# A change to a kernel

A Trainium2 kernel in Tile for eight cores. Each change is traced through the code before it is run; then its result is given, and at the end why.

## The inputs

From the reference program:

~~~python
kernel_name = 'mk_early_fusion_d1_tok_img256_r4_ef3f9c'
~~~

The reference program's inputs, by name, type and shape, before any split over the cores:

~~~text
x: bfloat16 [64, 64, 64, 1]
txt: bfloat16 [64, 32, 64]
L0_tok_p_w: bfloat16 [32, 3]
L0_tok_p_b: bfloat16 [32]
L0_tok_fw: bfloat16 [4, 2, 32, 32, 12, 12, 2]
L0_tok_w1_w: bfloat16 [4, 32, 32]
L0_tok_w1_b: bfloat16 [4, 32]
L0_tok_w2_w: bfloat16 [4, 32, 32]
L0_tok_w2_b: bfloat16 [4, 32]
L0_tok_q1_w: bfloat16 [4, 32]
L0_tok_q1_b: bfloat16 [4]
L0_tok_q2_w: bfloat16 [1, 4]
L0_tok_q2_b: bfloat16 [1]
L0_ffn_Wg: bfloat16 [64, 8]
L0_ffn_bg: bfloat16 [8]
L0_ffn_bias: bfloat16 [8]
L0_ffn_W1: bfloat16 [8, 64, 128]
L0_ffn_b1: bfloat16 [8, 128]
L0_ffn_W2: bfloat16 [8, 128, 64]
L0_ffn_b2: bfloat16 [8, 64]
~~~

## The kernel

This version passes the check below.

~~~python
import numpy as np
import ml_dtypes
from concourse import mybir, bass
import concourse.tile as tile
BF = mybir.dt.bfloat16
F32 = mybir.dt.float32
F16 = mybir.dt.float16
ACTF = mybir.ActivationFunctionType
ALU = mybir.AluOpType
AX = mybir.AxisListType
SH = ("core_a", "core_b", "hbm")
GROUPS = [list(range(8))]
def input_shard_spec():
    return {"x": (SH, None, None, None), "txt": (SH, None, None)}
def _consts():
    bf = ml_dtypes.bfloat16
    f = {}
    n = np.arange(64)
    kx = np.concatenate([np.arange(12), np.arange(52, 64)])
    ky = np.arange(12)
    phx = 2 * np.pi * np.outer(kx, n) / 64
    phy = 2 * np.pi * np.outer(ky, n) / 64
    cx, sx = np.cos(phx) / 8, np.sin(phx) / 8
    cy, sy = np.cos(phy) / 8, np.sin(phy) / 8
    E = np.zeros((4, 32, 2, 2, 64))
    E[:, :24, 0, 0], E[:, :24, 0, 1] = cx, sx
    E[:, :24, 1, 0], E[:, :24, 1, 1] = -sx, cx
    perm = [(r % 4) * 6 + r // 4 for r in range(24)] + list(range(24, 32))
    f["E"] = E[:, perm].reshape(128, 256)
    w = np.where(ky == 0, 1.0, 2.0)[:, None]
    Cy = np.zeros((4, 16, 2, 2, 2, 2, 32))
    for o in range(2):
        Cy[:, :12, o, 0, :, o, :] = (w * cy).reshape(12, 2, 32)
        Cy[:, 1:12, o, 1, :, o, :] = (-2 * sy[1:]).reshape(11, 2, 32)
        Cy[:, 12, o, 0, :, o, :] = 8.0
    f["Cy"] = Cy.reshape(128, 256)
    Fy = np.zeros((2, 2, 32, 2, 12, 2))
    for o in range(2):
        Fy[:, o, :, 0, :, o] = cy.T.reshape(2, 32, 12)
        Fy[:, o, :, 1, :, o] = -sy.T.reshape(2, 32, 12)
    f["Fy"] = Fy.reshape(128, 48)
    Fx = np.zeros((2, 64, 2, 24, 2, 2))
    for b in range(2):
        Fx[b, :, 0, :, 0, b], Fx[b, :, 0, :, 1, b] = cx.T, -sx.T
        Fx[b, :, 1, :, 0, b], Fx[b, :, 1, :, 1, b] = sx.T, cx.T
    f["Fx"] = Fx.reshape(128, 192)
    F0 = np.zeros((2, 64, 2, 24))
    F0[:, :, 0], F0[:, :, 1] = cx.T, -sx.T
    f["F0"] = F0.reshape(128, 48)
    Y0 = np.zeros((2, 64, 12, 2))
    Y0[0, :, :, 0], Y0[0, :, :, 1] = cy.T, -sy.T
    Y0[1, :, :, 0], Y0[1, :, :, 1] = sy.T, cy.T
    f["Y0"] = Y0.reshape(128, 24)
    names16 = ["E", "Cy", "Fy", "Fx", "F0", "Y0"]
    c16 = np.concatenate([f[k] for k in names16], axis=1).astype(np.float16)
    off16, o = {}, 0
    for k in names16:
        off16[k] = (o, f[k].shape[1])
        o += f[k].shape[1]
    g = {}
    g["I"] = np.eye(128)
    p = np.arange(128)
    mV = np.zeros((2, 32, 2, 2, 2, 2))
    for t in range(2):
        mV[t, :, 0, 0, t, 0] = 1
        mV[t, :, 0, 1, t, 1] = 1
        mV[t, :, 1, 0, t, 1] = 1
        mV[t, :, 1, 1, t, 0] = -1
    g["mV"] = mV.reshape(128, 8)
    g["mY"] = (p[:, None] % 32 == np.arange(32)[None, :])
    mX = np.zeros((128, 2, 32))
    for yh in range(2):
        for y in range(32):
            mX[yh * 32 + y, yh, y] = 1
    g["mX"] = mX.reshape(128, 64)
    So = np.zeros((128, 16, 2, 2, 32))
    for q in range(16):
        for o2 in range(2):
            So[q * 2 + o2, q, :, o2, :] = 1
    g["So"] = So.reshape(128, 2048)
    e0 = np.zeros((128, 128))
    e0[0, 0::32] = 1
    g["e0"] = e0
    U = np.zeros((2, 64, 65))
    for d in range(63):
        U[:, d, d] = 1
        U[:, d, 63] = -1
    U[:, 63, 64] = 1
    g["U"] = U.reshape(128, 65)
    lin = np.linspace(0.0, 1.0, 64)
    GX = np.fft.rfft2(np.broadcast_to(lin[:, None], (64, 64)), norm="ortho")
    GY = np.fft.rfft2(np.broadcast_to(lin[None, :], (64, 64)), norm="ortho")
    rows = np.zeros((5, 24, 12, 2))
    for r, z in ((0, GX), (1, GY)):
        v = np.stack([z[kx][:, :12].real, z[kx][:, :12].imag], -1)
        hi = v.astype(bf).astype(np.float64)
        rows[r] = hi
        rows[r + 2] = v - hi
    rows[4, 0, 0, 0] = 64.0
    rows = rows.reshape(5, 4, 6, 3, 4, 2).transpose(0, 1, 4, 2, 3, 5).reshape(5, 576)
    gxr = np.zeros((5, 512))
    row = np.tile(lin, 8)
    hi = row.astype(bf).astype(np.float64)
    gxr[0], gxr[1] = hi, row - hi
    cg = np.concatenate([rows, gxr, np.full((5, 8), 64.0)], axis=1).astype(bf)
    cs = g.pop("So")[:32].astype(bf)
    namesb = ["I", "mV", "mY", "mX", "e0", "U"]
    cb = np.concatenate([np.asarray(g[k], np.float64) for k in namesb], axis=1).astype(bf)
    offb, o = {}, 0
    for k in namesb:
        offb[k] = (o, g[k].shape[1])
        o += g[k].shape[1]
    gy = lin.reshape(2, 32).T
    gyp = np.tile(gy, (4, 1)).astype(np.float32)
    return c16, off16, cb, offb, cg, cs, gyp
def kernel(tc, ins, outs):
    nc = tc.nc
    c16_np, off16, cb_np, offb, cg_np, cs_np, gy_np = _consts()
    c16_d = nc.inline_tensor(c16_np, name="c16")
    cb_d = nc.inline_tensor(cb_np, name="cbf")
    cg_d = nc.inline_tensor(cg_np, name="cgr")
    cs_d = nc.inline_tensor(cs_np, name="cso")
    gy_d = nc.inline_tensor(gy_np, name="cgy")
    out = outs[0]
    ins = {k: v[tuple(slice(None) for _ in v.shape)] for k, v in ins.items()}
    ET = mybir.EngineType
    from contextlib import ExitStack
    with ExitStack() as es:
        cp = es.enter_context(tc.sbuf_pool(name="cp", bufs=1))
        wp = es.enter_context(tc.sbuf_pool(name="wp", bufs=2))
        qp = es.enter_context(tc.psum_pool(name="qp", bufs=2))
        es1 = es.enter_context(ExitStack())
        gp = es1.enter_context(tc.psum_pool(name="gp", bufs=6))
        cnt = [0]
        def G(shape, dt=F32):
            cnt[0] += 1
            return gp.tile(shape, dt, name=f"g{cnt[0]}", tag="g")
        def QB():
            cnt[0] += 1
            return qp.tile([128, 512], F32, name=f"q{cnt[0]}", tag="Q")
        x_sb = cp.tile([128, 4, 64], BF, name="x_sb")
        nc.sync.dma_start(out=x_sb[:], in_=ins["x"].rearrange("(q b) x y o -> (b x) q (y o)", b=2))
        c16 = cp.tile([128, c16_np.shape[1]], F16, name="c16s")
        nc.scalar.dma_start(out=c16[:], in_=c16_d[:, :])
        warm = cp.tile([1, 1], F32, name="warm")
        nc.vector.memset(warm[:], 0.0)
        nc.scalar.activation(warm[:], warm[:], ACTF.Exp)
        cb = cp.tile([128, cb_np.shape[1]], BF, name="cbs")
        cg = cp.tile([5, cg_np.shape[1]], BF, name="cgs")
        cs = cp.tile([32, cs_np.shape[1]], BF, name="css")
        def C16(k):
            o, n = off16[k]
            return c16[:, o:o + n]
        def CB(k):
            o, n = offb[k]
            return cb[:, o:o + n]
        pw = ins["L0_tok_p_w"]
        pw0b = cp.tile([128, 32, 3], BF, name="pw0b")
        nc.sync.dma_start(out=pw0b[:].rearrange("p i c -> p (i c)"),
                          in_=pw.rearrange("i c -> (i c)").unsqueeze(0).to_broadcast([128, 96]))
        prow = cp.tile([5, 32], BF, name="prow")
        for a in range(2):
            nc.gpsimd.dma_start(out=prow[a * 2:a * 2 + 2], in_=pw[:, 1:3].rearrange("i c -> c i"))
        nc.gpsimd.dma_start(out=prow[4:5], in_=ins["L0_tok_p_b"].unsqueeze(0))
        nc.sync.dma_start(out=cg[:], in_=cg_d[:, :])
        fw = ins["L0_tok_fw"]
        wr = []
        def load_fw(l, behind=None):
            raw = wp.tile([128, 32, 72, 2], BF, name="raw", tag="raw")
            if behind is not None:
                nc.vector.tensor_copy(raw[:, 0, 0, :], behind[:, 0, 0:2])
            for h in range(2):
                for mh in range(2):
                    g0 = (h * 2 + mh) * 32
                    nc.sync.dma_start(
                        out=raw[g0:g0 + 32].rearrange("p o m c -> p o (m c)"),
                        in_=fw[l, h, :, :, mh * 6:(mh + 1) * 6].rearrange("i o x y c -> i o (x y c)"),
                    )
            return raw
        def sort_fw(l, raw):
            w = wp.tile([128, 72, 32, 2], BF, name=f"wr{l}", tag="wr")
            src = raw[:].rearrange("p o m c -> p o (m c)").bitcast(F32).rearrange("p o m -> p m o")
            dst = w[:].rearrange("p m o c -> p m (o c)").bitcast(F32)
            if l == 0:
                nc.vector.tensor_copy(dst[:, 0:38], src[:, 0:38])
                nc.scalar.copy(dst[:, 38:61], src[:, 38:61])
                nc.gpsimd.tensor_copy(dst[:, 61:72], src[:, 61:72])
            else:
                for a in range(0, 72, 12):
                    nc.gpsimd.tensor_copy(dst[:, a:a + 12], src[:, a:a + 12])
            wr.append(w)
        raw0 = load_fw(0)
        w1n = cp.tile([32, 4, 32], BF, name="w1n")
        txt_sb = cp.tile([128, 2, 64], BF, name="txt_sb")
        txt_r = ins["txt"].rearrange("b (q s) d -> (b q) (s d)", s=2)
        nc.gpsimd.dma_start(out=txt_sb[:].rearrange("p s d -> p (s d)"), in_=txt_r)
        nc.gpsimd.dma_start(out=w1n[:], in_=ins["L0_tok_w1_w"].rearrange("l o i -> o l i"))
        nc.gpsimd.dma_start(out=cb[:], in_=cb_d[:, :])
        brow = cp.tile([128, 4, 64], BF, name="brow")
        nc.vector.memset(brow[:].rearrange("p l n -> p (l n)").bitcast(F32), 0.0)
        nc.gpsimd.dma_start(out=brow[0:1, :, 0:32], in_=ins["L0_tok_w1_b"].unsqueeze(0))
        w2n = cp.tile([32, 4, 32], BF, name="w2n")
        nc.gpsimd.dma_start(out=w2n[:], in_=ins["L0_tok_w2_w"].rearrange("l o i -> o l i"))
        w2br = cp.tile([1, 4, 32], BF, name="w2br")
        nc.scalar.dma_start(out=w2br[:], in_=ins["L0_tok_w2_b"].unsqueeze(0))
        pcol = cp.tile([32, 8], BF, name="pcol")
        q1T = cp.tile([32, 4], BF, name="q1T")
        nc.scalar.dma_start(out=q1T[:], in_=ins["L0_tok_q1_w"].rearrange("m i -> i m"))
        nc.scalar.dma_start(out=pcol[:, 0:3], in_=pw[:, :])
        nc.scalar.dma_start(out=pcol[:, 3:4], in_=ins["L0_tok_p_b"].unsqueeze(1))
        P_sb, D_sb = [], []
        for h in range(2):
            p_ = cp.tile([128, 2, 3, 8, 32], BF, name=f"P_sb{h}")
            nc.vector.memset(p_[:].rearrange("p u g j k -> p (u g j k)").bitcast(F32), 0.0)
            P_sb.append(p_)
            d = cp.tile([128, 2, 16, 16, 2], BF, name=f"D_sb{h}")
            nc.gpsimd.memset(d[:].rearrange("p c q k o -> p (c q k o)").bitcast(F32), 0.0)
            D_sb.append(d)
        Xbd = [cp.tile([128, 4, 18, 4, 8], BF, name=f"Xbd{h}") for h in range(2)]
        nc.vector.memset(Xbd[0][:].rearrange("p q n g j -> p (q n g j)").bitcast(F32), 0.0)
        nc.gpsimd.memset(Xbd[1][:].rearrange("p q n g j -> p (q n g j)").bitcast(F32), 0.0)
        load = [0.0, 0.0]
        def pick(n):
            a, d = load[0] + 60 + 0.833 * n, load[1] + 75 + 1.04 * n
            if a <= d:
                load[0] = a
                return 0
            load[1] = d
            return 1
        def ev(o, i, n, relu=False):
            if pick(n) == 0:
                if relu:
                    nc.scalar.activation(o, i, ACTF.Relu)
                else:
                    nc.scalar.copy(o, i)
            elif relu:
                nc.vector.tensor_scalar(o, i, 0.0, None, op0=ALU.max)
            else:
                nc.vector.tensor_copy(o, i)
        L0w = cp.tile([128, 24, 32], BF, name="L0w")
        nc.vector.tensor_tensor(
            L0w[:], C16("Y0").unsqueeze(2).to_broadcast([128, 24, 32]),
            pw0b[:, :, 0].unsqueeze(1).to_broadcast([128, 24, 32]), op=ALU.mult)
        t0 = [G([128, 96]) for _ in range(2)]
        for bp in range(4):
            for b2 in range(2):
                for ri in range(2):
                    nc.tensor.matmul(
                        t0[b2][ri * 64:ri * 64 + 64, bp * 24:bp * 24 + 24],
                        x_sb[b2 * 64:b2 * 64 + 64, bp, :],
                        C16("F0")[b2 * 64:b2 * 64 + 64, ri * 24:ri * 24 + 24],
                        start=True, stop=True)
        T0 = cp.tile([128, 24, 4, 2], BF, name="T0")
        for b2 in range(2):
            (nc.scalar.copy if b2 else nc.vector.tensor_copy)(
                T0[:, :, :, b2], t0[b2][:].rearrange("p (q k) -> p k q", k=24))
        X_sb = [[cp.tile([128, 4, 144], BF, name=f"X_sb{i}{h}") for h in range(2)] for i in range(2)]
        hps = [G([128, 288]) for _ in range(4)]
        for q in range(4):
            for g in range(4):
                nc.tensor.matmul(
                    hps[q][g * 32:g * 32 + 32, :], prow[:, :],
                    cg[0:5, (g * 4 + q) * 36:(g * 4 + q) * 36 + 36].unsqueeze(2).to_broadcast([5, 36, 8]),
                    start=True, stop=True, tile_position=(0, g * 32))
        for q in range(4):
            for g3 in range(3):
                for c in range(2):
                    for g in range(4):
                        ky = g3 * 4 + q
                        o = hps[q][g * 32:g * 32 + 32, :].rearrange(
                            "p (k y c b) -> p k y c b", k=6, y=3, c=2)[:, :, g3, c, :]
                        nc.tensor.matmul(
                            o, L0w[:, ky * 2 + c, :],
                            T0[:, g * 6:g * 6 + 6].rearrange("p k q b -> p k (q b)"),
                            start=False, stop=True, skip_group_check=True)
        def spread(i, h):
            for g in range(4):
                o = Xbd[h][g * 32:g * 32 + 32, :, :, g].rearrange("p q n j -> p (q n) j").bitcast(F32)
                s_ = X_sb[i][h][g * 32:g * 32 + 32].rearrange("p q (n j) -> p (q n) j", j=8).bitcast(F32)
                if g % 2:
                    nc.scalar.copy(o, s_)
                    load[0] += 330
                else:
                    nc.vector.tensor_copy(o, s_)
                    load[1] += 220
        for h in range(2):
            for q in range(4):
                ev(X_sb[0][h][:, q].rearrange("p (n b) -> p n b", b=4),
                   hps[q][:].rearrange("p (n b) -> p n b", b=8)[:, :, h * 4:h * 4 + 4], 144)
            spread(0, h)
        nc.gpsimd.dma_start(out=pcol[:, 4:8], in_=ins["L0_tok_w2_b"].rearrange("l i -> i l"))
        nc.gpsimd.dma_start(out=cs[:], in_=cs_d[:, :])
        q1b = cp.tile([128, 1], BF, name="q1b")
        q2p = cp.tile([128, 1], BF, name="q2p")
        nc.gpsimd.dma_start(out=q1b[:], in_=ins["L0_tok_q1_b"].unsqueeze(1).to_broadcast([4, 32]))
        nc.gpsimd.dma_start(out=q2p[:], in_=ins["L0_tok_q2_w"].rearrange("o m -> m o").to_broadcast([4, 32]))
        q2b = cp.tile([128, 1], BF, name="q2b")
        nc.gpsimd.dma_start(out=q2b[:], in_=ins["L0_tok_q2_b"].unsqueeze(0).to_broadcast([128, 1]))
        gyp = cp.tile([128, 2], F32, name="gyp")
        nc.gpsimd.dma_start(out=gyp[:], in_=gy_d[:, :])
        raws = {}
        def load_after(l):
            raws[l] = load_fw(l, X_sb[0][0])
        w1e = cp.tile([32, 4, 2, 32, 2], BF, name="w1e")
        for t in range(2):
            nc.vector.tensor_copy(w1e[:, :, t], w1n[:].unsqueeze(3).to_broadcast([32, 4, 32, 2]))
        w2e = cp.tile([32, 4, 4, 32], BF, name="w2e")
        V = cp.tile([128, 4, 2, 4, 32], BF, name="V")
        def prep_V():
            vps = G([128, 4, 32])
            for l in range(4):
                nc.tensor.matmul(vps[:, l], w1e[:, l].rearrange("p t o c -> p (t o c)"), CB("I")[0:32, 0:32], start=True, stop=True)
            for l in range(4):
                nc.vector.tensor_tensor(
                    V[:, l].rearrange("p a b o -> p (a b) o"), vps[:, l].unsqueeze(1).to_broadcast([128, 8, 32]),
                    CB("mV").unsqueeze(2).to_broadcast([128, 8, 32]), op=ALU.mult)
        W2T = cp.tile([128, 4, 32], BF, name="W2T")
        lA = []
        A_sb = cp.tile([32, 16], BF, name="A_sb")
        Abc = cp.tile([128, 16, 16], BF, name="Abc")
        Q = [None, None]
        qbias = cp.tile([128, 2], F32, name="qbias")
        q2blk = cp.tile([128, 32], BF, name="q2blk")
        q2pf = cp.tile([128, 2], F32, name="q2pf")
        def prep_w2():
            for l in range(4):
                nc.vector.tensor_copy(w2e[:, l], w2n[:, l].unsqueeze(1).to_broadcast([32, 4, 32]))
            w2ps = G([128, 4, 32])
            for l in range(4):
                nc.tensor.matmul(w2ps[:, l], w2e[:, l].rearrange("p r c -> p (r c)"), CB("I")[0:32, 0:32], start=True, stop=True)
            nc.scalar.copy(W2T[:], w2ps[:])
        def prep_A():
            aps = G([32, 16])
            for l in range(4):
                nc.tensor.matmul(aps[:, l * 4:l * 4 + 4], w2n[:, l], q1T[:], start=True, stop=True)
            nc.vector.tensor_copy(A_sb[:], aps[:])
            abc = G([128, 16, 16])
            for q in range(16):
                nc.tensor.matmul(abc[:, q], cs[:, q * 128:q * 128 + 128], A_sb[:], start=True, stop=True)
            nc.scalar.copy(Abc[:], abc[:])
        def make_lA(l):
            t = cp.tile([128, 16, 4, 32], BF, name=f"lA{l}")
            for q in range(0, 16, 4):
                nc.gpsimd.tensor_tensor(
                    t[:, q:q + 4],
                    Abc[:, q:q + 4, l * 4:l * 4 + 4].unsqueeze(3).to_broadcast([128, 4, 4, 32]),
                    CB("mY").unsqueeze(1).unsqueeze(1).to_broadcast([128, 4, 4, 32]), op=ALU.mult)
            lA.append(t)
        gxl = cp.tile([2, 128], BF, name="gxl")
        lX = cp.tile([64, 2, 4, 32], BF, name="lX")
        xT = cp.tile([64, 512], BF, name="xT")
        def prep_Q():
            q1e = cp.tile([32, 4, 32], BF, name="q1e")
            nc.vector.tensor_copy(q1e[:], q1T[:].unsqueeze(2).to_broadcast([32, 4, 32]))
            pw1d = cp.tile([32, 2], BF, name="pw1d")
            nc.vector.tensor_copy(pw1d[:], pcol[:, 1:2].to_broadcast([32, 2]))
            pw0e = cp.tile([32, 64], BF, name="pw0e")
            nc.vector.tensor_copy(pw0e[:], pcol[:, 0:1].to_broadcast([32, 64]))
            nc.vector.tensor_copy(q2pf[:, 0:1], q2p[:])
            nc.vector.tensor_copy(q2pf[:, 1:2], q2b[:])
            nc.vector.tensor_scalar(q2blk[:], CB("mY"), q2pf[:, 0:1], None, op0=ALU.mult)
            q1ef = q1e[:].rearrange("p m y -> p (m y)")
            xtp = G([64, 512], BF)
            for bp in range(4):
                nc.tensor.transpose(xtp[:, bp * 128:bp * 128 + 128], x_sb[:, bp, :], CB("I"))
            nc.scalar.copy(xT[:], xtp[:])
            sm = G([128, 256])
            nc.tensor.matmul(sm[:, 0:8], q1ef, pcol[:], start=True, stop=True)
            nc.tensor.matmul(sm[0:64, 8:12], pw0e[:], q1T[:], start=True, stop=True)
            nc.tensor.matmul(sm[0:2, 128:256], pw1d[:], q1ef, start=True, stop=True)
            bt = cp.tile([128, 12], F32, name="bt")
            nc.vector.tensor_copy(bt[:, 0:8], sm[:, 0:8])
            nc.vector.tensor_copy(bt[0:64, 8:12], sm[0:64, 8:12])
            nc.vector.tensor_copy(gxl[:], sm[0:2, 128:256])
            cst = cp.tile([128, 1], F32, name="cst")
            nc.vector.reduce_sum(cst[:], bt[:, 3:8], axis=AX.X)
            for m in range(4):
                nc.vector.tensor_scalar(lX[:, :, m], CB("mX")[0:64].rearrange("p (h y) -> p h y", h=2), bt[0:64, 8 + m:9 + m], None, op0=ALU.mult)
            nc.vector.tensor_tensor(cst[:], cst[:], q1b[:], op=ALU.add)
            nc.vector.tensor_scalar(qbias[:], gyp[:], bt[:, 2:3], cst[:], op0=ALU.mult, op1=ALU.add)
        def init_Q():
            for yh in range(2):
                Q[yh] = QB()
                nc.tensor.matmul(Q[yh][:], gxl[:], cg[0:2, 576:1088], start=True, stop=True, skip_group_check=True)
                nc.tensor.matmul(Q[yh][:], lX[:, yh].rearrange("p m y -> p (m y)"), xT[:], start=False, stop=True, skip_group_check=True)
        NT = 6
        h_all = cp.tile([128, NT, 64], F32, name="h_all")
        f_all = cp.tile([128, NT, 64], F32, name="f_all")
        pwc = cp.tile([128, 8], F32, name="pwc")
        nc.gpsimd.memset(pwc[:], -0.5)
        qT = cp.tile([128, NT, 128], BF, name="qT")
        Vt = {}
        Kt = {}
        def stats(src, n, nm):
            bs = wp.tile([128, n, 6], F32, name=nm + "bs", tag=nm + "bs")
            mv = wp.tile([128, n, 2], F32, name=nm + "mv", tag=nm + "mv")
            for i in range(n):
                nc.vector.bn_stats(bs[:, i], src[:, i])
            for i in range(n):
                nc.vector.bn_aggr(mv[:, i], bs[:, i])
            return mv
        def scale(src, n, nm):
            mv = stats(src, n, nm)
            var = mv[:, :, 1]
            ta = wp.tile([128, n], F32, name=nm + "ta", tag=nm + "ta")
            nc.vector.tensor_scalar(ta[:], var, 1e-5, 1e-24, op0=ALU.add, op1=ALU.mult)
            v64 = wp.tile([128, n], F32, name=nm + "v6", tag=nm + "v6")
            nc.vector.tensor_scalar(v64[:], var, 64.0, None, op0=ALU.mult)
            nc.vector.tensor_tensor(ta[:], v64[:], ta[:], op=ALU.max)
            sc = wp.tile([128, n], F32, name=nm + "sc", tag=nm + "sc")
            nc.gpsimd.tensor_tensor(sc[:], ta[:], pwc[:, 0:n], op=ALU.pow)
            return mv, v64, sc
        def keys(mv, v64, sc, t0_, n, nm, PT):
            mine = cp.tile([128, 2 * n, 64], BF, name=nm + "mine")
            f = f_all[:, t0_:t0_ + n]
            for i in range(n):
                nc.vector.tensor_scalar(mine[:, i], h_all[:, t0_ + i], mv[:, i, 0:1], sc[:, i:i + 1], op0=ALU.subtract, op1=ALU.mult)
            nc.vector.memset(mine[:, 0:n, 63:64], 1.0)
            kp = PT()
            for i in range(n // 2):
                nc.tensor.matmul(kp[:, i * 128:i * 128 + 128], mine[:, 2 * i:2 * i + 2].rearrange("p a d -> p (a d)"), CB("I"), start=True, stop=True)
            for i in range(n):
                nc.vector.tensor_scalar(f[:, i], h_all[:, t0_ + i], mv[:, i, 0:1], sc[:, i:i + 1], op0=ALU.subtract, op1=ALU.mult)
            nc.scalar.copy(mine[:, n:2 * n].rearrange("p a d -> p (a d)"), kp[:, 0:n * 64])
            evt = cp.tile([128, 8, 2 * n * 64], BF, name=nm + "ev")
            with tc.collective(replica_groups=GROUPS, shared_outs=[evt[:]], sems=1) as cc:
                (recv,) = cc.sems
                k = cc.remote_dma_broadcast_einops(
                    evt[:], mine[:].rearrange("p a d -> p (a d)"), remote_sem=recv, repeat="R p f -> S p R f")
                cc.wait_inc(recv, k, acquire=[evt[:]])
            qd = wp.tile([128, n, 2, 64], BF, name=nm + "qd", tag=nm + "qd")
            mx = wp.tile([128, n], F32, name=nm + "mx", tag=nm + "mx")
            nc.vector.tensor_tensor(mx[:], v64[:], sc[:], op=ALU.mult)
            nc.vector.scalar_tensor_tensor(mx[:], mx[:], -1.0, sc[:], op0=ALU.mult, op1=ALU.mult)
            for a in range(2):
                nc.vector.tensor_tensor(qd[:, :, a, 0:63], f[:, :, 0:63],
                                        f[:, :, 63:64].to_broadcast([128, n, 63]), op=ALU.subtract)
            nc.vector.tensor_copy(qd[:, :, :, 63], mx[:].unsqueeze(2).to_broadcast([128, n, 2]))
            qps = PT()
            for i in range(n):
                nc.tensor.matmul(qps[:, i * 128:i * 128 + 128], qd[:, i].rearrange("p a d -> p (a d)"), CB("I"), start=True, stop=True)
            nc.scalar.copy(qT[:, t0_:t0_ + n].rearrange("p t q -> p (t q)"), qps[:, 0:n * 128])
            for r in range(8):
                for i in range(n // 2):
                    pr = t0_ // 2 + i
                    Kt[(r, pr)] = evt[:, r, n * 64 + i * 128:n * 64 + i * 128 + 128]
                    for a in range(2):
                        Vt[(r, pr, a)] = evt[:, r, (2 * i + a) * 64:(2 * i + a) * 64 + 64]
        S = [{}, {}]
        RS = {}
        def q1_acc(l, q0, n, h=None):
            for q in range(q0, q0 + n):
                for yh in range(2):
                    o = Q[yh][:] if h is None else Q[yh][:, h * 256:h * 256 + 256]
                    i = RS[l][yh * 64:yh * 64 + 64, q]
                    nc.tensor.matmul(
                        o, lA[l][yh * 64:yh * 64 + 64, q].rearrange("p m y -> p (m y)"),
                        i.rearrange("p h n -> p (h n)") if h is None else i[:, h],
                        start=False, stop=True, skip_group_check=True)
        def mix(l, h):
            pp = [G([128, 2, 24, 8]) for _ in range(3)]
            for g3 in range(3):
                for u in range(2):
                    for k6 in range(6):
                        for t in range(2):
                            q = 2 * u + t
                            nc.tensor.matmul(
                                pp[g3][t * 64:t * 64 + 64, u, k6 * 4:k6 * 4 + 4].rearrange("p g j -> p (g j)"),
                                wr[l][:, k6 * 12 + g3 * 4 + q].rearrange("p o c -> p (o c)"),
                                Xbd[h][:, q, k6 * 3 + g3].rearrange("p g j -> p (g j)"),
                                start=True, stop=True)
                ev(P_sb[h][:, :, g3, :, 0:24].rearrange("p u j k -> p u k j"), pp[g3][:], 384)
        def st1(l, h):
            dps = [G([128, 512]) for _ in range(2)]
            for kk in range(6):
                g3, u = kk // 2, kk % 2
                for c in range(2):
                    nc.tensor.matmul(
                        dps[kk // 3][:, (kk % 3) * 128:(kk % 3) * 128 + 128],
                        P_sb[h][:, u, g3, c * 4:c * 4 + 4].rearrange("p j k -> p (j k)"),
                        V[:, l, c].rearrange("p a o -> p (a o)"),
                        start=(c == 0), stop=(c == 1))
            nc.tensor.matmul(dps[1][:, 384:448], CB("e0"), brow[:, l], start=True, stop=True)
            for t in range(2):
                nk = 6 + t
                o = D_sb[h][:].rearrange("p c q k o -> p (c q) k o")[:, :, t * 6:t * 6 + nk, :].rearrange(
                    "p n k o -> p k n o")
                ev(o, dps[t][:, 0:nk * 64].rearrange("p (k n o) -> p k n o", n=32, o=2), nk * 64)
        def st2(l, h):
            S[h]["T"] = T_sb = wp.tile([128, 2, 4, 4, 64], BF, name="T_sb", tag="T_sb")
            tps = [G([128, 2, 4, 64]) for _ in range(4)]
            for og in range(4):
                for c in range(2):
                    for bq in range(4):
                        nc.tensor.matmul(
                            tps[bq][:, :, og, :],
                            D_sb[h][bq * 32:bq * 32 + 32, c, og * 4:og * 4 + 4].rearrange("p q k o -> p (q k o)"),
                            C16("E")[bq * 32:bq * 32 + 32, c * 128:c * 128 + 128],
                            start=(c == 0), stop=(c == 1))
            for bq in range(4):
                ev(T_sb[:].rearrange("p r g b x -> p (r g) b x")[:, :, bq, :],
                   tps[bq][:].rearrange("p r g x -> p (r g) x"), 512)
        def st3(l, h, ogp):
            if ogp == 0 and h == 0:
                RS[l] = wp.tile([128, 16, 2, 256], BF, name="r_sb", tag="r_sb")
            r_sb, T_sb = RS[l], S[h]["T"]
            rps = [G([128, 512]) for _ in range(4)]
            for ri in range(2):
                for q in range(4):
                    nc.tensor.matmul(
                        rps[q][:],
                        C16("Cy")[q * 32:q * 32 + 32, ri * 128:ri * 128 + 128],
                        T_sb[q * 32:q * 32 + 32, ri, ogp * 2:ogp * 2 + 2].rearrange("p g b x -> p (g b x)"),
                        start=(ri == 0), stop=(ri == 1))
            for q in range(4):
                ev(r_sb[:, ogp * 8:ogp * 8 + 8, h].rearrange("p (g q) n -> p q g n", q=4)[:, q],
                   rps[q][:].rearrange("p (g n) -> p g n", g=2), 512, relu=True)
        def f1(l, h, bl):
            r_sb = RS[l]
            if bl == 0:
                S[h]["T2"] = wp.tile([128, 2, 24, 32], BF, name="T2", tag="T2")
            for g in range(2):
                t2 = G([128, 24, 16])
                for q in range(8):
                    nc.tensor.matmul(
                        t2[:, :, q * 2:q * 2 + 2], r_sb[:, g * 8 + q, h, bl * 128:bl * 128 + 128],
                        C16("Fy"), start=True, stop=True)
                ev(S[h]["T2"][:, bl, :, g * 16:g * 16 + 16], t2[:], 384)
        def f2(l, h):
            T2 = S[h]["T2"]
            S[h]["R"] = R = wp.tile([128, 24, 3, 2, 4], BF, name="R", tag="R")
            for bl in range(2):
                rp = G([128, 24, 3, 4])
                for g3 in range(3):
                    for ri in range(2):
                        nc.tensor.matmul(
                            rp[:, :, g3, :],
                            T2[:, bl, ri * 12 + g3 * 4:ri * 12 + g3 * 4 + 4].rearrange("p k c -> p (k c)"),
                            C16("Fx")[:, ri * 96:ri * 96 + 96],
                            start=(ri == 0), stop=(ri == 1))
                ev(R[:].rearrange("p k y c b -> p (k y c) b")[:, :, bl * 2:bl * 2 + 2],
                   rp[:].rearrange("p k y (c b) -> p (k y c) b", c=2), 288)
        def w2(l, h):
            R = S[h]["R"]
            hps = [G([128, 144]) for _ in range(4)]
            for g in range(4):
                for q in range(4):
                    nc.tensor.matmul(
                        hps[q][g * 32:g * 32 + 32, :], W2T[q * 32:q * 32 + 32, l],
                        R[q * 32:q * 32 + 32, g * 6:g * 6 + 6].rearrange("p k y c b -> p (k y c b)"),
                        start=True, stop=True, tile_position=(q * 32, g * 32))
            nc.tensor.matmul(hps[0][0:32, 0:4], w2br[0:1, l], cg[0:1, 1088:1092], start=False, stop=True,
                             tile_position=(0, 0), skip_group_check=True)
            for q in range(4):
                nc.vector.tensor_tensor(X_sb[(l + 1) % 2][h][:, q], hps[q][:], X_sb[l % 2][h][:, q], op=ALU.add)
                load[1] += 230
            spread((l + 1) % 2, h)
        nc.vector.tensor_copy(h_all[:, 0:2], txt_sb[:])
        kt = scale(h_all, 2, "kt")
        QL = [(l, q) for l in range(3) for q in range(16)]
        def qpairs(n):
            for _ in range(n):
                if QL:
                    q1_acc(*QL.pop(0), 1)
        with tc.manual_schedule(engines={ET.PE, ET.Pool, ET.DVE, ET.Activation}):
            load_after(1)
            sort_fw(0, raw0)
            mix(0, 0)
            prep_V()
            st1(0, 0)
            prep_w2()
            sort_fw(1, raws[1])
            raws[2] = load_fw(2)
            st2(0, 0)
            prep_A()
            make_lA(0)
            st3(0, 0, 0)
            for slot in range(1, 9):
                h = (slot - 1) % 2
                l = (slot - 1) // 2
                h2 = 1 - h
                l2 = slot // 2
                st3(l, h, 1)
                if l2 < 4:
                    mix(l2, h2)
                if l < 3:
                    f1(l, h, 0)
                if l2 < 4:
                    st1(l2, h2)
                if l < 3:
                    f1(l, h, 1)
                if slot == 1:
                    prep_Q()
                if slot == 3:
                    keys(*kt, 0, 2, "kt", lambda: G([128, 512]))
                if slot == 7:
                    q1_acc(3, 0, 10, 0)
                if slot > 2:
                    qpairs(2)
                if l2 < 4:
                    st2(l2, h2)
                if l < 3:
                    f2(l, h)
                if slot > 1:
                    qpairs(3)
                if slot == 7:
                    q1_acc(3, 10, 6, 0)
                if l < 3:
                    w2(l, h)
                if l2 < 4:
                    st3(l2, h2, 0)
                if slot == 1:
                    init_Q()
                else:
                    qpairs(3)
                if slot == 7:
                    q1_acc(3, 0, 8, 1)
                if slot == 8:
                    q1_acc(3, 8, 8, 1)
                if slot % 2 == 1 and l < 2:
                    sort_fw(l + 2, raws[l + 2])
                    if l + 3 < 4:
                        raws[l + 3] = load_fw(l + 3)
                if slot % 2 == 0 and l < 3:
                    make_lA(l + 1)
        W1s = cp.tile([128, 4, 128], BF, name="W1s")
        W1v = ins["L0_ffn_W1"].rearrange("(j a) d e -> a d j e", a=2)
        for a in range(2):
            nc.sync.dma_start(out=W1s[a * 64:a * 64 + 64], in_=W1v[a])
        W2s = cp.tile([128, 8, 64], BF, name="W2s")
        nc.sync.dma_start(out=W2s[:], in_=ins["L0_ffn_W2"].rearrange("e h d -> h e d"))
        b1n = cp.tile([8, 128], BF, name="b1n")
        nc.sync.dma_start(out=b1n[:], in_=ins["L0_ffn_b1"])
        b1p = G([128, 8])
        nc.tensor.matmul(b1p[:], b1n[:], CB("I")[0:8, 0:8], start=True, stop=True)
        b1T = cp.tile([128, 8], F32, name="b1T")
        nc.vector.tensor_copy(b1T[:], b1p[:])
        b2r = cp.tile([1, 8, 64], BF, name="b2r")
        nc.sync.dma_start(out=b2r[:], in_=ins["L0_ffn_b2"].unsqueeze(0))
        one = cp.tile([1, 128], BF, name="one")
        nc.vector.memset(one[:], 1.0)
        Wgs = cp.tile([64, 8], BF, name="Wgs")
        nc.sync.dma_start(out=Wgs[:], in_=ins["L0_ffn_Wg"])
        gb = cp.tile([128, 2, 8], BF, name="gb")
        nc.sync.dma_start(out=gb[:, 0], in_=ins["L0_ffn_bg"].unsqueeze(0).to_broadcast([128, 8]))
        nc.sync.dma_start(out=gb[:, 1], in_=ins["L0_ffn_bias"].unsqueeze(0).to_broadcast([128, 8]))
        gbs = cp.tile([128, 8], F32, name="gbs")
        nc.vector.tensor_tensor(gbs[:], gb[:, 0], gb[:, 1], op=ALU.add)
        zrow = cp.tile([1, 128], BF, name="zrow")
        nc.vector.memset(zrow[:], 0.0)
        es1.close()
        sp = es.enter_context(tc.psum_pool(name="sp", bufs=2))
        ap = es.enter_context(tc.psum_pool(name="ap", bufs=1))
        att = ap.tile([128, 2, 512], F32, name="att")
        ATT = [att[:, 0, 0:256], att[:, 1, 0:256], att[:, 0, 256:512]]
        def scores(blk, prs2):
            s = sp.tile([128, 2, 512], F32, name="s", tag="s")
            for k, (r, p) in enumerate(prs2):
                for a in range(2):
                    nc.tensor.matmul(
                        s[:, a, k * 256:k * 256 + 256], Kt[(r, p)][a * 64:a * 64 + 64, :],
                        qT[a * 64:a * 64 + 64, blk * 2:blk * 2 + 2].rearrange("p t q -> p (t q)"), start=True, stop=True)
            pt = wp.tile([128, 2, 512], BF, name="pt", tag="pt", bufs=3)
            nc.scalar.activation(pt[:], s[:], ACTF.Exp)
            return blk, prs2, pt
        def values(blk, prs2, pt):
            for k, (r, p) in enumerate(prs2):
                for a in range(2):
                    nc.tensor.matmul(ATT[blk][a * 64:a * 64 + 64], Vt[(r, p, a)], pt[:, a, k * 256:k * 256 + 256],
                                     start=False, stop=True, skip_group_check=True)
        TX = [[(2 * i, 0), (2 * i + 1, 0)] for i in range(4)]
        IM = [[(2 * i, p), (2 * i + 1, p)] for p in (1, 2) for i in range(4)]
        def epilogue(blk):
            t0 = blk * 2
            at = wp.tile([128, 256], BF, name="at", tag="at")
            nc.vector.tensor_copy(at[:], ATT[blk])
            yield 1
            un = QB()
            unv = un[:, 0:130].rearrange("p (t d) -> p t d", t=2)
            for i in range(2):
                nc.tensor.matmul(unv[:, i], at[:, i * 128:i * 128 + 128], CB("U"), start=True, stop=True)
            dn1 = wp.tile([128, 2, 1], F32, name="dn1", tag="dn1")
            nc.vector.tensor_copy(dn1[:], unv[:, :, 64:65])
            fc = wp.tile([128, 2, 64], F32, name="fc", tag="fc")
            for i in range(2):
                nc.vector.scalar_tensor_tensor(fc[:, i], f_all[:, t0 + i], dn1[:, i], unv[:, i, 0:64], op0=ALU.mult, op1=ALU.add)
            flo = wp.tile([128, 2], F32, name="flo", tag="flo")
            nc.vector.tensor_scalar(flo[:], dn1[:, :, 0], 5e-12, None, op0=ALU.mult)
            nc.vector.tensor_tensor(flo[:], flo[:], flo[:], op=ALU.mult)
            sq = wp.tile([128, 2, 64], F32, name="sq", tag="sq")
            ss = wp.tile([128, 2], F32, name="ss", tag="ss")
            nc.vector.tensor_tensor(sq[:], fc[:], fc[:], op=ALU.mult)
            nc.vector.reduce_sum(ss[:], sq[:], axis=AX.X)
            nc.vector.tensor_tensor(ss[:], ss[:], flo[:], op=ALU.max)
            rn = wp.tile([128, 2], F32, name="rn", tag="rn")
            nc.gpsimd.tensor_tensor(rn[:], ss[:], pwc[:, 0:2], op=ALU.pow)
            h1 = wp.tile([128, 2, 64], F32, name="h1", tag="h1")
            for i in range(2):
                nc.vector.scalar_tensor_tensor(h1[:, i], fc[:, i], rn[:, i:i + 1], h_all[:, t0 + i], op0=ALU.mult, op1=ALU.add)
            mv = stats(h1, 2, "e")
            vr = wp.tile([128, 2], F32, name="vr", tag="vr")
            nc.vector.tensor_scalar(vr[:], mv[:, :, 1], 1e-5, None, op0=ALU.add)
            rs = wp.tile([128, 2], F32, name="rs", tag="rs")
            nc.gpsimd.tensor_tensor(rs[:], vr[:], pwc[:, 0:2], op=ALU.pow)
            x2 = wp.tile([128, 2, 64], BF, name="x2", tag="x2")
            for i in range(2):
                nc.vector.tensor_scalar(x2[:, i], h1[:, i], mv[:, i, 0:1], rs[:, i:i + 1], op0=ALU.subtract, op1=ALU.mult)
            yield 5
            xp = QB()
            for i in range(2):
                for a in range(2):
                    nc.tensor.matmul(xp[a * 64:a * 64 + 64, i * 128:i * 128 + 128], x2[:, i], CB("I"), start=True, stop=True)
            xT2 = wp.tile([128, 256], BF, name="xT2", tag="xT2")
            nc.vector.tensor_copy(xT2[:], xp[:, 0:256])
            yield 1
            lg = QB()
            lgv = lg[:, 0:16].rearrange("p (t e) -> p t e", t=2)
            for i in range(2):
                nc.tensor.matmul(lgv[:, i], xT2[0:64, i * 128:i * 128 + 128], Wgs[:], start=True, stop=True)
            ls = wp.tile([128, 2, 8], F32, name="ls", tag="ls")
            nc.vector.tensor_tensor(ls[:], lgv, gbs[:].unsqueeze(1).to_broadcast([128, 2, 8]), op=ALU.add)
            hh = wp.tile([128, 8, 256], BF, name="hh", tag="hh")
            for jj in range(2):
                hp_ = [QB(), QB()]
                for j in range(2):
                    for a in range(2):
                        nc.tensor.matmul(hp_[a][:, j * 256:j * 256 + 256], W1s[a * 64:a * 64 + 64, jj * 2 + j],
                                         xT2[a * 64:a * 64 + 64], start=True, stop=True)
                for j in range(2):
                    for a in range(2):
                        e = (jj * 2 + j) * 2 + a
                        if a == 0 and blk == 2:
                            nc.scalar.activation(hh[:, e], hp_[a][:, j * 256:j * 256 + 256], ACTF.Relu, bias=b1T[:, e:e + 1])
                        else:
                            nc.vector.tensor_scalar(hh[:, e], hp_[a][:, j * 256:j * 256 + 256], b1T[:, e:e + 1], 0.0, op0=ALU.add, op1=ALU.max)
                if jj == 0:
                    yield 2
            m8 = wp.tile([128, 2, 8], F32, name="m8", tag="m8")
            for i in range(2):
                nc.vector.max(m8[:, i], ls[:, i])
            ex = wp.tile([128, 2, 8], F32, name="ex", tag="ex")
            nc.vector.tensor_tensor(ex[:], ls[:], m8[:, :, 0:1].to_broadcast([128, 2, 8]), op=ALU.subtract)
            nc.scalar.activation(ex[:], ex[:], ACTF.Exp)
            mk = wp.tile([128, 2, 8], F32, name="mk", tag="mk")
            nc.vector.tensor_tensor(mk[:], ls[:], m8[:, :, 1:2].to_broadcast([128, 2, 8]), op=ALU.is_ge)
            nc.vector.tensor_tensor(mk[:], mk[:], ex[:], op=ALU.mult)
            dn = wp.tile([128, 2], F32, name="dn", tag="dn")
            nc.vector.reduce_sum(dn[:], mk[:], axis=AX.X)
            nc.vector.reciprocal(dn[:], dn[:])
            cw = wp.tile([128, 2, 8], F32, name="cw", tag="cw")
            nc.vector.tensor_tensor(cw[:], mk[:], dn[:].unsqueeze(2).to_broadcast([128, 2, 8]), op=ALU.mult)
            yield 2
            om = cp.tile([128, 2, 64], BF, name=f"om{blk}")
            yc = wp.tile([128, 2, 8, 64], BF, name="yc", tag="yc")
            for i in range(2):
                yp = QB()
                ypv = yp[:].rearrange("p (e d) -> p e d", e=8)
                nc.tensor.matmul(yp[:], one[:], b2r[:].rearrange("p e d -> p (e d)"), start=True, stop=True, skip_group_check=True)
                for e in range(8):
                    nc.tensor.matmul(ypv[:, e], hh[:, e, i * 128:i * 128 + 128], W2s[:, e], start=False, stop=True, skip_group_check=True)
                nc.vector.tensor_tensor(yc[:, i], ypv, cw[:, i].unsqueeze(2).to_broadcast([128, 8, 64]), op=ALU.mult)
            yield 2
            yo = QB()
            for i in range(2):
                for e in range(8):
                    nc.tensor.matmul(yo[:, i * 64:i * 64 + 64], CB("I"), yc[:, i, e], start=(e == 0), stop=(e == 7))
            nc.vector.tensor_tensor(om[:].rearrange("p t d -> p (t d)"), yo[:, 0:128], h1[:].rearrange("p t d -> p (t d)"), op=ALU.add)
            ov = nc.dram_tensor(f"ov{blk}", [8, 128, 128], BF)[:, :, :]
            with tc.collective(replica_groups=GROUPS, shared_outs=[ov], sems=1) as cc:
                (recv,) = cc.sems
                k = cc.remote_dma_broadcast_einops(ov, om[:].rearrange("p t d -> p (t d)"), remote_sem=recv, repeat="R p f -> S R p f")
                cc.wait_inc(recv, k, acquire=[ov])
            s0 = 64 if blk == 0 else (blk - 1) * 32
            for r0 in (0, 4):
                eng = nc.scalar if blk == 2 and r0 else nc.sync
                eng.dma_start(out=out[r0 * 8:r0 * 8 + 32, s0:s0 + 32, :].rearrange("n s d -> n (s d)"),
                              in_=ov[r0:r0 + 4].rearrange("r (b q) f -> (r b) (q f)", b=8))
        state = {"prev": None, "pend": []}
        def run(blk, prs2):
            cur = scores(blk, prs2)
            if state["prev"]:
                values(*state["prev"])
            state["prev"] = cur
            for g in list(state["pend"]):
                g[1] -= 1
                if g[1] <= 0:
                    g[1] = next(g[0], None)
                    if g[1] is None:
                        state["pend"].remove(g)
        def flush():
            values(*state["prev"])
            state["prev"] = None
        with tc.manual_schedule(engines={ET.PE}):
            for b in range(2):
                nc.tensor.matmul(att[:, b], zrow[:], cg[0:1, 0:512], start=True, stop=True, skip_group_check=True)
            run(0, TX[0])
            Qr = cp.tile([128, 2, 512], BF, name="Qr")
            for kk in range(2):
                qi = [Q[yh][:].rearrange("p (b x) -> p b x", b=8)[:, :, kk * 32:kk * 32 + 32].rearrange(
                    "p b (q k) -> p b q k", k=2) for yh in range(2)]
                qo = [Qr[:, yh, kk * 256:kk * 256 + 256].rearrange("p (k b q) -> p b q k", k=2, b=8) for yh in range(2)]
                nc.scalar.activation(qo[0], qi[0], ACTF.Relu, bias=qbias[:, 0:1])
                nc.vector.tensor_scalar(qo[1], qi[1], qbias[:, 1:2], 0.0, op0=ALU.add, op1=ALU.max)
            hp = QB()
            hpv = hp[:, 0:256].rearrange("p (k h y) -> p k h y", k=4, h=2)
            for k in range(4):
                for yh in range(2):
                    nc.tensor.matmul(hpv[:, k, yh], Qr[:, yh, k * 128:k * 128 + 128], q2blk[:], start=True, stop=True)
            nc.vector.tensor_scalar(h_all[:, 2:6].rearrange("p k d -> p (k d)"), hp[:, 0:256], q2pf[:, 1:2], None, op0=ALU.add)
            ki = scale(h_all[:, 2:6], 4, "ki")
            for i in range(1, 4):
                run(0, TX[i])
            flush()
            keys(*ki, 2, 4, "ki", QB)
            nc.gpsimd.tensor_scalar(f_all[:], f_all[:], 4.0, None, op0=ALU.mult)
            for blk, prs in ((1, TX), (0, IM), (1, IM), (2, TX + IM)):
                for pr in prs:
                    run(blk, pr)
                if prs is not TX:
                    if blk == 2:
                        flush()
                    state["pend"].append([epilogue(blk), 1])
            while state["pend"]:
                for g in list(state["pend"])[::-1]:
                    if next(g[0], None) is None:
                        state["pend"].remove(g)
~~~

## The check

Each version is built for the chip and then run in the instruction-level simulator with its race detector on. The run must end, and the outputs must be finite and agree with the reference within bounds. A version can fail by a data race, a semaphore race, a deadlock, NaN or inf, wrong values, a read of memory that it has not written, or a refusal by the build. The simulator fills memory that was never written with NaN and refuses most reads of bytes that still belong to an earlier tile. Tile gives a tile its slot at its first write; tiles of one tag take their slots in the order in which the code first writes them, while other ready work may be reordered; a deadlock over slots is found when the kernel is built. The race detector takes semaphore waits and drains, with what follows from them, as order. Queue order serves between TensorE's matmuls and transposes, except in the row-tile case below; on another engine it does not order a compute instruction's write after an earlier compute instruction's read, whatever the distance. It also counts as data races, when nothing orders them, two engines on one PSUM bank and 32-partition quadrant, reads included; two matmuls from different row tiles of one tiling mode into one bank and quadrant; and two Pool instructions in which different Q7 cores both read or both write the same 16 partitions, the cores being counted from each operand's start partition. A wait on an engine's compute instruction covers its earlier compute instructions. Most reads of SBUF or PSUM bytes last written under another tensor's name are refused, padding included.

## Change 1, to the kernel above

~~~diff
--- before.py
+++ after.py
@@ -660,7 +660,7 @@
                     nc.tensor.matmul(
                         s[:, a, k * 256:k * 256 + 256], Kt[(r, p)][a * 64:a * 64 + 64, :],
                         qT[a * 64:a * 64 + 64, blk * 2:blk * 2 + 2].rearrange("p t q -> p (t q)"), start=True, stop=True)
-            pt = wp.tile([128, 2, 512], BF, name="pt", tag="pt", bufs=3)
+            pt = wp.tile([128, 2, 512], BF, name="pt", tag="pt", bufs=4)
             nc.scalar.activation(pt[:], s[:], ACTF.Exp)
             return blk, prs2, pt
         def values(blk, prs2, pt):
@@ -757,13 +757,17 @@
                 ypv = yp[:].rearrange("p (e d) -> p e d", e=8)
                 nc.tensor.matmul(yp[:], one[:], b2r[:].rearrange("p e d -> p (e d)"), start=True, stop=True, skip_group_check=True)
                 for e in range(8):
+                    if e == 4 and blk < 2:
+                        yield 1
                     nc.tensor.matmul(ypv[:, e], hh[:, e, i * 128:i * 128 + 128], W2s[:, e], start=False, stop=True, skip_group_check=True)
                 nc.vector.tensor_tensor(yc[:, i], ypv, cw[:, i].unsqueeze(2).to_broadcast([128, 8, 64]), op=ALU.mult)
-            yield 2
+                yield 1
             yo = QB()
             for i in range(2):
                 for e in range(8):
                     nc.tensor.matmul(yo[:, i * 64:i * 64 + 64], CB("I"), yc[:, i, e], start=(e == 0), stop=(e == 7))
+                if i == 0 and blk < 2:
+                    yield 1
             nc.vector.tensor_tensor(om[:].rearrange("p t d -> p (t d)"), yo[:, 0:128], h1[:].rearrange("p t d -> p (t d)"), op=ALU.add)
             ov = nc.dram_tensor(f"ov{blk}", [8, 128, 128], BF)[:, :, :]
             with tc.collective(replica_groups=GROUPS, shared_outs=[ov], sems=1) as cc:
@@ -775,22 +779,21 @@
                 eng = nc.scalar if blk == 2 and r0 else nc.sync
                 eng.dma_start(out=out[r0 * 8:r0 * 8 + 32, s0:s0 + 32, :].rearrange("n s d -> n (s d)"),
                               in_=ov[r0:r0 + 4].rearrange("r (b q) f -> (r b) (q f)", b=8))
-        state = {"prev": None, "pend": []}
+        lag, pend = [], []
         def run(blk, prs2):
-            cur = scores(blk, prs2)
-            if state["prev"]:
-                values(*state["prev"])
-            state["prev"] = cur
-            for g in list(state["pend"]):
+            lag.append(scores(blk, prs2))
+            if len(lag) > 2:
+                values(*lag.pop(0))
+            for g in list(pend):
                 g[1] -= 1
                 if g[1] <= 0:
                     g[1] = next(g[0], None)
                     if g[1] is None:
-                        state["pend"].remove(g)
+                        pend.remove(g)
         def flush():
-            values(*state["prev"])
-            state["prev"] = None
-        with tc.manual_schedule(engines={ET.PE}):
+            while lag:
+                values(*lag.pop(0))
+        with tc.manual_schedule(engines={ET.PE, ET.Activation}):
             for b in range(2):
                 nc.tensor.matmul(att[:, b], zrow[:], cg[0:1, 0:512], start=True, stop=True, skip_group_check=True)
             run(0, TX[0])
@@ -813,14 +816,14 @@
             flush()
             keys(*ki, 2, 4, "ki", QB)
             nc.gpsimd.tensor_scalar(f_all[:], f_all[:], 4.0, None, op0=ALU.mult)
-            for blk, prs in ((1, TX), (0, IM), (1, IM), (2, TX + IM)):
+            for blk, prs, end in ((1, TX[:2], 0), (0, IM, 1), (1, TX[2:] + IM, 1), (2, TX + IM, 1)):
                 for pr in prs:
                     run(blk, pr)
-                if prs is not TX:
+                if end:
                     if blk == 2:
                         flush()
-                    state["pend"].append([epilogue(blk), 1])
-            while state["pend"]:
-                for g in list(state["pend"])[::-1]:
+                    pend.append([epilogue(blk), 2])
+            while pend:
+                for g in pend[::-1]:
                     if next(g[0], None) is None:
-                        state["pend"].remove(g)
+                        pend.remove(g)
~~~

### Trace

1. Hunks in order.
- `pt` goes from `bufs=3` to `bufs=4` in pool `wp`; each slot is 2·512·2 = 2048 bytes per partition.
- The `yp` loop of `epilogue` gains `yield 1` at `e == 4` for `blk < 2`. The `yield 2` after the two token tiles becomes `yield 1` after each tile. Touches tag "Q" PSUM tiles.
- The `yo` loop gains `yield 1` after `i == 0` for `blk < 2`.
- `state` becomes the lists `lag` and `pend`; values now trail scores by two.
- The manual schedule now covers Activation as well as PE.
- The block order becomes (1, TX[:2]), (0, IM), (1, TX[2:]+IM), (2, TX+IM); epilogues are queued with count 2; the final drain walks `pend[::-1]`.

2. `pt`: are four slots enough? `run` appends a new score before popping, so three entries are live at `len(lag) > 2`. The popped one has its `values` issued directly after. Three live of four; closed. Growth is 2 KiB per partition; the total cannot be formed quickly from the lines, so it stays a small residual risk.

3. Score tiles `s`: `sp` has two slots, and each `s` has one reader, the Exp written directly after its matmuls. The third `scores` waits for the first Exp, which precedes it in the code. The extra lag does not extend `s`. Closed.

4. Does any epilogue read `ATT[blk]` before the last values are issued? After the eight runs of (0, IM), `lag` holds the last two of block 0 and epilogue 0 enters with count 2. Next run: pops the first of them, count 1. Second run: pops the last of them, then count 0 and `nc.vector.tensor_copy(at[:], ATT[blk])` is emitted. Every value precedes it. Block 1 goes the same way into block 2's runs. For block 2 `flush()` empties `lag` first. Closed by `values(*lag.pop(0))` standing ahead of the `pend` loop in `run`.

5. Are all pairs counted once? Block 0: TX[0] to TX[3] before `flush`, then IM. Block 1: TX[:2], then TX[2:]+IM. Block 2: TX+IM. Each gets 12. `ATT[0]` and `ATT[2]` share bank 0, and the DVE copy of `ATT[0]` meets PE writes to `ATT[2]`; both are views of the one tile `att`, so the framework orders the same-bank pair. All values matmuls use `start=False`, so the set written-bits make them add, as the Trainium skill's PSUM page states. Closed.

6. Activation in the manual schedule: Exp of `scores`, Relu into `Qr`, the two copies in `keys`, Exp of `ex`, Relu of block 2's `hh`, and block 2's output DMA on `nc.scalar`. Code order is a topological order of the data dependences, so fixing ACT to it adds no data cycle. What it leaves open is slot waits, taken next.

7. Tag "Q" has two slots (`qp`, `bufs=2`), and the new yields leave a Q tile half-written across a switch of generator. Which other epilogue can then ask for Q tiles? Number the runs after epilogue 0 is queued; call the epilogues e0, e1, e2.
- Run 2: e0 copies `at`, count 1. Run 3: `un`, count 5. Run 8: `xp`, count 1. Run 9: `lg` and the jj=0 pair, count 2. Run 10: count 1; block 1 ends, e1 enters with 2.
- Run 11: e0 jj=1 pair, count 2. Run 12: e1 copies `at`.
- Run 13: e0 writes `yp` for i=0, e 0–3, and yields. Then e1 writes `un`. Two Q tiles, two slots. `un` needs no later PE work, so it frees. Fine.
- Run 14: e0 finishes that `yp`. Run 15: second `yp` half; run 16: its rest. e1 only counts down 4, 3, 2.
- Run 17: `yo` i=0. Run 18: e0 finishes `yo` and ends; only afterwards e1 writes `xp`. Fine.
- Run 19: e1 `lg` and jj=0, count 2. Run 21: jj=1, count 2. Run 22: count 1; block 2's twelve runs end.
So inside the runs no overlap needs a third slot.

8. The final drain: `pend` is [e1, e2], walked as e2 then e1, one `next` each, counts ignored.
- Pass 1: e2 copies `at`. e1 resumes after `cw`: first `yp`, e 0–3, yields at `e == 4`.
- Pass 2: e2 writes `un`, using the other slot; runs to `yield 5`. e1 writes e 4–7, `yc[:, 0]`, and yields; that `yp` is released.
- Pass 3: e2 writes `xp` and copies it to `xT2`. e1 takes its second `yp` (i=1), e 0–3, and yields. That slot is held: four matmuls and the `yc[:, 1]` read are still to come.
- Pass 4: e2 goes first: `lg = QB()`, then `hp_ = [QB(), QB()]`.

9. Can pass 4 be served? Slot A holds e1's `yp`. `lg` takes slot B once `xT2` has been copied, and frees it after `ls`. `hp_[0]` then takes slot B with its j=0, a=0 matmul. The next matmul, j=0, a=1, is the first write to `hp_[1]` and needs a slot. Slot B cannot free: `hp_[0]` still awaits its j=1 matmul, which comes after this one. Slot A cannot free: the matmuls `e` 4–7 into `yp` are emitted only when e1 gets its turn in pass 4, after both of e2's `hp_` matmul groups.

10. Could the scheduler move e1's matmuls forward? They are PE instructions inside `tc.manual_schedule(engines={ET.PE, ET.Activation})`, so PE keeps code order. First writes of the tag also keep code order. `hp_[1]`'s first write waits on PE work queued behind it: a cycle. In the old code `yp` was never split over a yield, so e2 found both slots free of unfinished PE work.

11. Correction check on the count: would `blk < 2` exclude this case? e1 has `blk` 1, so its split is active. e2's own `yp` is unsplit, but it is the requester in pass 4. The cycle stands.

12. Remaining place: `yo` split for e1 would come later in the drain and is not reached. `ov` and the output DMAs are unchanged. No race or wrong value was found.

13. Weighing: the slot cycle in drain pass 4 follows from fixed PE order and two slots, on every schedule, and is found when the kernel is built, before any simulation. The small SBUF growth is a lesser alternative. The forecast is a deadlock over the "Q" slots.

Verdict before the run: it deadlocks (chance of passing: 4 in 100).

### Result

The version deadlocked.

~~~text
concourse.bass_interp.DeadlockException: Deadlock detected!
Tile q240_3339 (needed by I-3341, InstMatmult from kernel.py::727) is waiting for a slot of tag 'Q' of pool 'qp' (bufs=2); all of that tag's slots are held by q237_3326, q239_3338.
If the tiles on a line above must be live at the same time, raise bufs= for their tag or give some of them another tag.
Core 0, ins I-3342, InstMatmult from kernel.py::727 deadlocked waiting for instruction I-3341, InstMatmult from kernel.py::727 to start in instruction I-3342
Core 0, ins I-3343, InstMatmult from kernel.py::727 deadlocked waiting for instruction I-3342, InstMatmult from kernel.py::727 to start in instruction I-3343
Core 0, ins I-3344, InstActivation from kernel.py::733 deadlocked waiting for instruction I-3342, InstMatmult from kernel.py::727 to complete in instruction I-3344
Core 0, ins I-3345, InstTensorScalarPtr from kernel.py::735 deadlocked waiting for instruction I-3341, InstMatmult from kernel.py::727 to complete in instruction I-3345
Core 0, ins I-3345, InstTensorScalarPtr from kernel.py::735 deadlocked waiting for instruction I-3343, InstMatmult from kernel.py::727 to complete in instruction I-3345
Core 0, ins I-3346, InstActivation from kernel.py::733 deadlocked waiting for instruction I-3342, InstMatmult from kernel.py::727 to complete in instruction I-3346
Core 0, ins I-3346, InstActivation from kernel.py::733 deadlocked waiting for instruction I-3344, InstActivation from kernel.py::733 to start in instruction I-3346
Core 0, ins I-3347, InstTensorScalarPtr from kernel.py::735 deadlocked waitin
~~~

## Trying a fix

Steps 8 to 10 found it: q240 is e2's `hp_[1]`, wanted by I-3341; the holders are e1's split `yp` (q237) and `hp_[0]` (q239). A repair must leave e1 no unfinished Q tile at a drain yield, so both `blk < 2` splits, `yo`'s too, must spare block 1.

~~~diff
--- before.py
+++ after.py
@@ -758,5 +758,5 @@
                 nc.tensor.matmul(yp[:], one[:], b2r[:].rearrange("p e d -> p (e d)"), start=True, stop=True, skip_group_check=True)
                 for e in range(8):
-                    if e == 4 and blk < 2:
+                    if e == 4 and blk == 0:
                         yield 1
                     nc.tensor.matmul(ypv[:, e], hh[:, e, i * 128:i * 128 + 128], W2s[:, e], start=False, stop=True, skip_group_check=True)
@@ -767,5 +767,5 @@
                 for e in range(8):
                     nc.tensor.matmul(yo[:, i * 64:i * 64 + 64], CB("I"), yc[:, i, e], start=(e == 0), stop=(e == 7))
-                if i == 0 and blk < 2:
+                if i == 0 and blk == 0:
                     yield 1
             nc.vector.tensor_tensor(om[:].rearrange("p t d -> p (t d)"), yo[:, 0:128], h1[:].rearrange("p t d -> p (t d)"), op=ALU.add)
~~~

In the drain e1 now writes each `yp` whole in passes 1 and 2 and `yo` whole in pass 3, so e2 meets only finished tiles in pass 4. Block 0 keeps its splits: in run 13 its `yp` and e1's `un` fill the two slots, and its `yo` ends in run 18 before `xp`. SBUF adds up to roughly 196 KB per partition, under the limit. A race hidden by the deadlock remains the lesser risk. Chance of passing: 90 in 100.

The patched version passed the check.

The run confirms that the slot cycle is gone and that the first fault hid no other in the code that the patch kept; the patched version was not run on a chip. The patch cures the fault for the check and gives up block 1's finer interleaving in the drain. "must spare block 1" is too strong: draining e1 before e2 would also leave the slots free. The `yo` hunk was not tested alone, and of the SBUF figure the pass shows only that the total fits.

## Why change 1 failed

The rule: a tag's slot is freed only after the last use of its tile, and under `manual_schedule` PE keeps the written order. A tile that still awaits a matmul over a `yield` therefore needs a slot beyond what the next generator asks for at one time in its turn. The rule comes from the code and the message. Before the change each `yp` and `yo` was written and read with no yield in between, which protected these lines.

On a chip. The build stops while the instructions are being ordered, so no program exists and nothing reaches a chip.

The trace in hindsight. Steps 8 and 9 decided it, and step 10 closed the escape through reordering on PE. The run count in step 7 holds when recounted: block 2's twelve runs are 11 to 22, and no third Q tile is needed in them. Step 2 left the SBUF total unformed; the patched version keeps `bufs=4` for `pt` and passes, so space is settled. It also keeps the two-deep `lag`, the manual ACT order and the new block order, in line with steps 3 to 6. Step 12 left block 1's split `yo` aside. With `yp` whole and that split kept, `yo` would be half-written at the end of pass 3, and pass 4 would meet the same shortage; this case was not run.

To carry over. When a `yield` is put between the first write and the last read of a PSUM tile in interleaved generators under a manual PE order, list at every yield, the final drain included, the tiles that still await work of an engine kept in the written order. Add the most that any other generator needs at one time within a turn and compare the sum with `bufs`.
